# A change to a kernel

A Trainium2 kernel in raw Bass for eight cores. Each change is traced through the code before it is run; then its result is given, and at the end why.

## The inputs

From the reference program:

~~~python
kernel_name = 'mk_seq_postln_d1_jaxref_1024_97fcf8'
~~~

The reference program's inputs, by name, type and shape, before any split over the cores:

~~~text
L0_attn_x: float32 [16, 4096, 1024]
L0_attn_W_in: float32 [2048, 1024]
L0_attn_W_state: float32 [128, 1024]
L0_attn_W_dt: float32 [128, 1024]
L0_attn_b_dt: float32 [128]
L0_attn_A_log: float32 [128]
L0_attn_W_C: float32 [1024, 128]
L0_attn_D: float32 [1024]
L0_attn_W_out: float32 [1024, 1024]
L0_ffn_w1: float32 [4096, 1024]
L0_ffn_b1: float32 [4096]
L0_ffn_w2: float32 [1024, 4096]
L0_ffn_b2: float32 [1024]
~~~

## The kernel

This version passes the check below. Parts that the changes do not touch are left out, as marked.

~~~python
import contextlib
import numpy as np
import concourse.bass as bass
import concourse.mybir as mybir
from concourse.bass_utils import run_bass_kernel_spmd
F32 = mybir.dt.float32
BF16 = mybir.dt.bfloat16
F16 = mybir.dt.float16
AF = mybir.ActivationFunctionType
ALU = mybir.AluOpType
D = 1024
DC = 8
NST = 128
HID = 4096
L = 4096
NTOK = 2 * L
TA = 512
NT = NTOK // TA
NBLK = NTOK // 128
NS = NTOK // 1024
NG = 16
NB = NS * NG
NC = NTOK // 256
RES = 6
FOFF = 1536.0
EPS = 1e-5
DT_MAX = 10.0
DT_V = float(np.log(np.expm1(DT_MAX)))
RATE_EPS = 1e-4
SLOT = 7168
B3 = 4 * (NT - 2)
def ring(b):
    return (b % 3, b // 3) if b < B3 else (b % 2, (B3 + 2 - b % 2) // 3 + (b - B3) // 2)
def stored(n, i):
    return 16 * sum(1 for b in range(n) if ring(b)[0] == i)
def storedq(n, i):
    return 16 * sum(1 for b in range(8, n) if ring(b)[0] == i)
def prior(b):
    return max([c for c in range(b) if ring(c)[0] == ring(b)[0]], default=-1)
def regrouped(s):
    return 256 * ((s + 1) // 2)
A11, A12, A22, S1, S2, S3, S4 = range(7)
B11, B21, B22, T1, T2, T3, T4 = range(7)
def build_nc():
    nc = bass.Bass("TRN2", target_bir_lowering=False)
    xfm = nc.dram_tensor("xfm", [NT, 128, DC, TA], F32, kind="ExternalInput").ap()
    xtm = nc.dram_tensor("xtm", [NTOK, D], F32, kind="ExternalInput").ap()
    wu_d = nc.dram_tensor("wu_d", [128, DC, D], F32, kind="ExternalInput").ap()
    wsd_d = nc.dram_tensor("wsd_d", [128, DC, 256], F32, kind="ExternalInput").ap()
    wg_d = nc.dram_tensor("wg_d", [2, 128, DC, 512], F32, kind="ExternalInput").ap()
    wc_d = nc.dram_tensor("wc_d", [NST, D], F32, kind="ExternalInput").ap()
    wo_d = nc.dram_tensor("wo_d", [128, DC, D], F32, kind="ExternalInput").ap()
    w1_d = nc.dram_tensor("w1_d", [NG, 128, 4, 512], F32, kind="ExternalInput").ap()
    w2_d = nc.dram_tensor("w2_d", [2 * NG, 128, 4, 256], F32, kind="ExternalInput").ap()
    vecs = nc.dram_tensor("vecs", [128, 64], F32, kind="ExternalInput").ap()
    out_d = nc.dram_tensor("out_d", [NTOK, D], F32, kind="ExternalOutput").ap()
    x1s = nc.dram_tensor("x1s", [NTOK, D], BF16, kind="Internal").ap()
    xqs = nc.dram_tensor("xqs", [NTOK, D], F16, kind="Internal").ap()
    w1s = nc.dram_tensor("w1s", [NG, 128, 7 * 512], F16, kind="Internal").ap()
    w2s = nc.dram_tensor("w2s", [2 * NG, 128, 7 * 256], F16, kind="Internal").ap()
    xq0 = nc.dram_tensor("xq0", [128, 2, DC, TA], F16, kind="Internal").ap()
    hqs = nc.dram_tensor("hqs", [NC, 128, NG, 512], F16, kind="Internal").ap()
    b2s = nc.dram_tensor("b2s", [128, 8], BF16, kind="Internal").ap()
    CONST = 16512
    W = CONST + 1312
    ACT0 = W + NG * SLOT
    TOP = 229344
    def sb(name, shape, dtype, at):
        n = 1
        for s in shape[1:]:
            n *= s
        n *= 4 if dtype == F32 else 2
        assert at % 32 == 0 and at + n <= TOP, (name, at, n)
        return nc.alloc_sbuf_tensor_at(name, shape, dtype, offset=at)
# ... lines 75 to 96 left out
    n16 = sb("n16", [128, 2, 4], F32, CONST + 1056)
    w1w = [sb(f"w1w{g}", [128, 7, 4, 128], F16, W + g * SLOT) for g in range(NG)]
    w2w = [sb(f"w2w{p}", [128, 2, 7, 256], F16, W + p * SLOT) for p in range(NG)]
    SL = W + RES * SLOT
# ... lines 101 to 131 left out
    snc = sb("snc", [128, 512], F32, ACT0 + 71680)
    hqt = [sb(f"hqt{i}", [128, 4, 2, 256], F16, ACT0 + 73728 + i * 4096) for i in range(3)]
    w2f = sb("w2f", [128, 4, 256], F32, ACT0 + 86016)
    w2o = sb("w2o", [128, 8, 256], F16, ACT0 + 90112)
    hr = [sb(f"hr{i}", [128, NG, 2, 256], F16, ACT0 + i * 32768) for i in range(2)]
# ... lines 137 to 144 left out
    def halves(bank):
        return bank.rearrange("p (a b) -> p a b", b=256)
    with contextlib.ExitStack() as stk:
        en = stk.enter_context
        ps = [en(nc.psum_tensor(f"ps{i}", [128, 512], F32)) for i in range(8)]
        sem = {}
        for name in (
            "d_vec", "d_wu", "d_wg0", "d_wg1", "d_wc", "d_wo", "d_xb0", "d_xb1", "d_xb2", "d_xt0", "d_xt1", "d_xt2",
            "d_w1", "d_w1s", "d_x1s0", "d_x1s1", "d_x1s2", "d_xqs0", "d_xqs1", "d_xqs2", "d_b2s",
            "m_mm", "bt_mm", "dt_mm", "wo_mm", "g_mm", "y_mm",
            "const", "nrate", "bqa", "bqb", "bq", "m_cp", "vm", "cc", "scan", "hbv", "r1v", "smv", "mnv", "mqv", "varv",
            "nmv", "ln1", "ztv", "zv", "w1c", "w1q", "w1d",
            "rate1", "rate", "ex", "sp", "decv", "sqv", "lnvv", "rsdv", "silu", "t16v", "x1v", "w1a",
            "d_raw0", "d_raw1", "d_rg0", "d_rg1", "d_xq00", "d_xq01", "rk0", "rq0", "tp0", "rs", "tp", "d_hq0", "d_hq1", "d_hq2", "d_w2", "d_w2s",
            "p1", "p2", "p3", "p4", "p5", "p6", "p7",
            "sa", "sb", "sc", "c21", "w2a", "c11", "c12", "c22", "ka", "hqv", "rk", "tc", "w2c", "w2q", "w2t",
            "d_hr0", "d_hr1", "d_x1l", "d_b2r", "d_out0", "d_out1", "d_out2",
            "q1", "q2", "q3", "q4", "q5", "q6", "q7",
            "qa", "qb", "qc", "k11", "k12", "k21", "k22", "sct", "bn2", "ag2", "rc2", "ln2",
            "sd2", "ob", "obd", "xi",
        ):
            sem[name] = en(nc.semaphore(name))
        for g in range(RES, NG):
            sem[f"d_w1r{g}"] = en(nc.semaphore(f"d_w1r{g}"))
        for p in range(NG):
            sem[f"d_w2r{p}"] = en(nc.semaphore(f"d_w2r{p}"))
        block = en(nc.Block())
        @block.tensor
        def _(E):
# ... lines 174 to 192 left out
            for t in range(-1, NT + 1):
# ... lines 194 to 209 left out
                if t == NT - 1:
                    E.wait_ge(sem["zv"], 8 * t)
                    E.wait_ge(sem["hbv"], t + 1)
                    for j in range(DC):
# ... lines 214 to 225 left out
                        else:
                            E.wait_ge(sem["r1v"], 8 * u + j)
                        E.matmul(ps[2 + (16 * u + 9 + 2 * j) % 3][:, :], wc[:, j * 128:(j + 1) * 128],
                                 hb[t % 2][:], start=True, stop=True).then_inc(sem["y_mm"], 1)
                elif t >= 1:
# ... lines 231 to 234 left out
                    for j in range(DC):
                        if j >= 3:
                            E.wait_ge(sem["r1v"], 8 * u + j - 2)
                        elif u < NT - 1:
                            E.wait_ge(sem["ztv"], 8 * u + 6 + j)
                        elif j == 1:
                            E.wait_ge(sem["r1v"], 8 * u)
                        else:
                            E.wait_ge(sem["ztv"], 8 * u + 7 + j // 2)
# ... lines 244 to 249 left out
                if 0 <= t < NT - 1:
                    lag = 3 if t == 0 else 1
                    for e in range(DC + lag):
# ... lines 253 to 259 left out
                        if e >= lag:
# ... lines 261 to 267 left out
                            elif t >= 1:
                                E.wait_ge(sem["r1v"], 8 * u + 6 + y)
                            E.matmul(ps[2 + (16 * t + y) % 3][:, :], wc[:, y * 128:(y + 1) * 128],
                                     hb[t % 2][:], start=True, stop=True).then_inc(sem["y_mm"], 1)
            E.wait_ge(sem["cc"], NT)
            E.wait_ge(sem["silu"], 8 * NT)
            for n in range(NB + 1):
                s, g = n // NG, n % NG
                if n < NB:
                    w, rw, tw = w1w[g], raw[s % 2], tt[s % 2]
                    X, Y, Z = ps[n % 2], ps[6 + n % 2], ps[5 - n % 2]
                    if n == 0:
# ... lines 280 to 282 left out
                    if s == 0 and g >= RES:
                        E.wait_ge(sem[f"d_w1r{g}"], 16)
                    elif s == 0:
                        E.wait_ge(sem["w1d"], 4 * g + 4)
                    if n >= 2:
                        E.wait_ge(sem["c21"], n - 1)
                    for k in range(4):
                        mm = E.matmul(X[:, :], w[:, A11, k, :], rw[:, 0, k, :],
                                      start=(k == 0), stop=False, skip_group_check=True)
                    mm.then_inc(sem["p1"], 1)
                    if n >= 2:
                        E.wait_ge(sem["c11"], n - 1)
# ... lines 295 to 298 left out
                if n >= 1:
                    s0, g0 = (n - 1) // NG, (n - 1) % NG
                    w0, rw0, tw0 = w1w[g0], raw[s0 % 2], tt[s0 % 2]
                    X0, Z0 = ps[(n - 1) % 2], ps[5 - (n - 1) % 2]
                    if g0 == 0:
                        E.wait_ge(sem["tc"], 4 * s0 + 4)
                    E.wait_ge(sem["sc"], n)
                    for k in range(4):
                        mm = E.matmul(X0[:, :], w0[:, A22, k, :], tw0[:, 3, k, :],
                                      start=False, stop=(k == 3), skip_group_check=True)
                    mm.then_inc(sem["p4"], 1)
                if n < NB:
                    if g == 0:
                        E.wait_ge(sem["tc"], 4 * s + 2)
# ... lines 313 to 317 left out
                if n >= 1:
# ... lines 319 to 322 left out
                    mm.then_inc(sem["p3"], 1)
                if n < NB:
                    if n >= 2:
                        E.wait_ge(sem["c12"], n - 1)
                    elif n == 1:
                        E.wait_ge(sem["r1v"], 2 * NBLK - 1)
                    for k in range(4):
                        mm = E.matmul(Z[:, :], w[:, S1, k, :], tw[:, 0, k, :],
# ... lines 331 to 339 left out
            for n in range(NC + 1):
                if n < NC:
                    hw, sw = hr[n % 2], hs[n % 2]
                    X, Y, Z = ps[n % 2], ps[6 + n % 2], ps[5 - n % 2]
# ... lines 344 to 346 left out
                    else:
                        E.wait_ge(sem["c21"], NB - 1 + n)
                    for p in range(NG - 2 if n == 0 else NG):
                        if n == 0:
# ... lines 351 to 368 left out
                if n < NC:
                    if n >= 2:
                        E.wait_ge(sem["k11"], n - 1)
                    else:
                        E.wait_ge(sem["c11"], NB - 1 + n)
                    for p in range(NG):
                        if n == 0 and p == NG - 2:
                            for p1 in range(NG - 2, NG):
                                E.wait_ge(sem[f"d_w2r{p1}"], 32)
                                mm = E.matmul(halves(X), hw[:, p1, 0, 0:128], w2w[p1][:, :, B11, :],
                                              start=False, stop=False, skip_group_check=True)
                            mm.then_inc(sem["q1"], 1)
# ... lines 381 to 391 left out
                    else:
                        E.wait_ge(sem["c12"], NB - 1 + n)
                    for p in range(NG):
                        mm = E.matmul(halves(Z), sw[:, 0, p, :], w2w[p][:, :, T1, :],
# ... lines 396 to 403 left out
        def _(E):
# ... lines 405 to 433 left out
            def round_block(b):
                tb = t16[ring(b)[0]]
                E.wait_ge(sem["t16v"], b + 1)
                E.tensor_scalar(out=tb[:], in0=tb[:], scalar1=FOFF - 128.0, scalar2=FOFF + 127.0,
                                op0=ALU.max, op1=ALU.min).then_inc(sem["rk0"], 1)
                E.wait_ge(sem["rk0"], b + 1)
                E.tensor_scalar(out=tb[:], in0=tb[:], scalar1=FOFF, scalar2=None,
                                op0=ALU.subtract, op1=ALU.bypass).then_inc(sem["rq0"], 1)
                E.wait_ge(sem["rq0"], b + 1)
                E.transpose(ht[b // 4][:, :, b % 4, :], tb.rearrange("p (f j) -> p f j", f=32)
                            ).then_inc(sem["tp0"], 1)
            for t in range(-1, NT + 1):
# ... lines 446 to 461 left out
                g = t - 1
                wd = w1w[g].rearrange("p a k c -> p a (k c)") if 0 <= g < RES else w1o
                for j in range(DC):
                    if 0 <= u < NT:
# ... lines 466 to 473 left out
                        E.scalar_tensor_tensor(out=r1[b % 4][:, eh * 512:(eh + 1) * 512], in0=ps[2 + q % 3][:, :],
                                               scalar=1.0, in1=xt[b % 3][:, eh * 512:(eh + 1) * 512],
                                               op0=ALU.mult, op1=ALU.add,
                                               accum_out=sm[:, u % 2, m, eh:eh + 1]).then_inc(sem["r1v"], 1)
                    if t == NT - 1:
                        i = 8 * t + j
# ... lines 480 to 557 left out
                for e in range(DC + 1):
# ... lines 559 to 576 left out
                    if e == 3 and 0 <= u < NT - 1:
                        E.wait_ge(sem["r1v"], 8 * u + 8)
                        E.tensor_tensor(out=msq[:], in0=sm[:, u % 2, :, 0], in1=sm[:, u % 2, :, 1],
                                        op=ALU.add).then_inc(sem["smv"], 1)
# ... lines 581 to 593 left out
            E.wait_ge(sem["w1d"], 4 * NG)
            for n in range(NB + 1):
                s, g = n // NG, n % NG
                if n < NB:
                    E.wait_ge(sem["sa"], n + 1)
                    E.wait_ge(sem["p2"], n + 1)
                    if n >= 3:
                        E.wait_ge(sem[f"d_hq{n % 3}"], 16 * (n // 3))
                    E.tensor_tensor(out=hqt[n % 3][:, 0:2, 0, :], in0=halves(ps[6 + n % 2]), in1=halves(sna),
                                    op=ALU.add).then_inc(sem["c11"], 1)
                if n == 1:
                    E.wait_ge(sem["r1v"], 2 * NBLK)
                    E.tensor_tensor(out=msq[:], in0=sm[:, 1, :, 0], in1=sm[:, 1, :, 1],
                                    op=ALU.add).then_inc(sem["smv"], 1)
# ... lines 608 to 649 left out
                for i in range(8):
                    if n < NB and s + 1 < NS and g == (9 + i // 2 if s == 0 else 4 + i):
                        if i == 0 and s == 0:
                            E.wait_ge(sem["t16v"], NBLK)
                        elif i == 0:
                            E.wait_ge(sem["p4"], NG * s)
# ... lines 656 to 659 left out
                for i in range(8):
                    if n < NB and s + 1 < NS and g == (4 if s == 0 else 3) + i:
                        if i == 0:
                            E.wait_ge(sem[f"d_raw{(s + 1) % 2}"], 16 * ((s + 1) // 2 + 1))
# ... lines 664 to 666 left out
                for i in range(4):
                    s1 = 1 if n in (NG - 1, NG) else s + 1
                    if n < NB and s1 < NS and n == (NG - 1 + i // 2 if s1 == 1 else NG * s1 - 2 + i // 2):
                        rw, tw = raw[s1 % 2], tt[s1 % 2]
                        E.wait_ge(sem[f"d_rg{s1 % 2}"], regrouped(s1))
# ... lines 672 to 679 left out
                if n >= 1:
                    E.wait_ge(sem["p3"], n)
                    E.tensor_tensor(out=hqt[(n - 1) % 3][:, 2:4, 0, :], in0=halves(ps[5 - (n - 1) % 2]),
                                    in1=halves(snb[(n - 1) % 2]), op=ALU.add).then_inc(sem["c12"], 1)
                    E.wait_ge(sem["c12"], n)
                    E.wait_ge(sem["c21"], n)
                    E.tensor_scalar(out=hqt[(n - 1) % 3][:], in0=hqt[(n - 1) % 3][:], scalar1=FOFF,
                                    scalar2=FOFF + 127.0, op0=ALU.max, op1=ALU.min).then_inc(sem["ka"], 1)
                    E.wait_ge(sem["ka"], n)
                    E.tensor_scalar(out=hqt[(n - 1) % 3][:], in0=hqt[(n - 1) % 3][:], scalar1=FOFF,
                                    scalar2=None, op0=ALU.subtract, op1=ALU.bypass).then_inc(sem["hqv"], 1)
                if n < NB:
                    E.wait_ge(sem["sc"], n + 1)
                    E.wait_ge(sem["p5"], n + 1)
                    E.tensor_tensor(out=hqt[n % 3][:, 2:4, 1, :], in0=halves(ps[5 - n % 2]), in1=halves(snc),
                                    op=ALU.add).then_inc(sem["c22"], 1)
            E.wait_ge(sem["p4"], NG * (NS - 1))
# ... lines 697 to 712 left out
            for n in range(NC + 1):
# ... lines 714 to 787 left out
                if n < NC:
# ... lines 789 to 793 left out
                    if n + 1 < NC:
# ... lines 795 to 797 left out
                        else:
                            E.wait_ge(sem["p4"], NB)
                        E.tensor_tensor(out=sw[:, 0], in0=hw[:, :, 0, 128:256], in1=hw[:, :, 1, 128:256],
                                        op=ALU.add).then_inc(sem["sct"], 1)
# ... lines 802 to 820 left out
        def _(E):
# ... lines 822 to 827 left out
            for t in range(-2, NT + 1):
                a, v = t + 1, t - 2
                for m in range(-1, 4):
# ... lines 831 to 840 left out
                    if v >= 0 and m == -1:
                        E.wait_ge(sem["varv"], v + 1)
                        E.activation(out=lnv[:], in_=var[:], func=AF.Ln,
                                     bias=c_eps[:]).then_inc(sem["lnvv"], 1)
                        E.wait_ge(sem["lnvv"], v + 1)
                        E.activation(out=rsd[:, v % 2, :], in_=lnv[:], func=AF.Exp, scale=-0.5
                                     ).then_inc(sem["rsdv"], 1)
                    elif v >= 0:
                        b = 4 * v + m
                        i, used = ring(b)
                        E.wait_ge(sem["nmv"], v + 1)
                        E.wait_ge(sem[f"d_x1s{i}"], 16 * used)
                        E.activation(out=x1st[i][:], in_=r1[b % 4][:], func=AF.Identity,
                                     scale=rsd[:, v % 2, m:m + 1], bias=nmr[:, v % 2, m:m + 1]
                                     ).then_inc(sem["x1v"], 1)
                        E.wait_ge(sem["ln1"], v + 1)
                        if 0 <= prior(b) < 8:
                            E.wait_ge(sem["tp0"], prior(b) + 1)
                        elif prior(b) >= 8:
                            E.wait_ge(sem[f"d_xqs{i}"], storedq(b, i))
                        E.activation(out=t16[i][:], in_=r1[b % 4][:], func=AF.Identity,
                                     scale=r16[:, v % 2, m:m + 1], bias=n16[:, v % 2, m:m + 1]
                                     ).then_inc(sem["t16v"], 1)
                for e in range(DC):
                    if e >= 0 and t != -1 and max(a, 0) < NT:
                        i = 8 * max(a, 0) + e
                        E.wait_ge(sem["g_mm"], i + 1)
                        if i >= 12:
                            E.wait_ge(sem["ztv"], i - 11)
                        E.activation(out=sg[i % 12][:], in_=ps[5 + i % 3][:, :], func=AF.Silu
                                     ).then_inc(sem["silu"], 1)
                    if 0 <= t - 1 < NT - 1 and e < 4:
                        b = 4 * (t - 1) + e
                        E.wait_ge(sem["r1v"], 2 * b + 2)
                        if b >= 1:
                            E.wait_ge(sem["sqv"], b)
                        E.activation(out=sq[:], in_=r1[b % 4][:], func=AF.Square,
                                     accum_out=ssq[:, (t - 1) % 2, e:e + 1]).then_inc(sem["sqv"], 1)
                    if e == (DC - 1 if t == 0 else 5) and 0 <= t < NT:
                        E.wait_ge(sem["d_w1"], 16 * (t + 1))
                        if t >= 1:
                            E.wait_ge(sem["w1d"], 4 * t)
                        E.activation(out=w1h[:], in_=w1f[:], func=AF.Identity, scale=64.0,
                                     bias=c_off[:]).then_inc(sem["w1a"], 1)
            E.wait_ge(sem["w1d"], 4 * NG)
            E.wait_ge(sem["bq"], 1)
            for n in range(NB + 1):
                s, g, g0 = n // NG, n % NG, (n - 1) % NG
                if n < NB:
                    E.wait_ge(sem["p1"], n + 1)
                    if n >= 1:
                        E.wait_ge(sem["c11"], n)
                    E.activation(out=sna[:], in_=ps[n % 2][:, :], func=AF.Identity,
                                 bias=b1o[:, g:g + 1]).then_inc(sem["sa"], 1)
                    if n < 2:
                        m = 2 * n
                        b = 4 * (NT - 1) + m
                        E.wait_ge(sem["r1v"], 2 * b + 2)
                        E.wait_ge(sem["sqv"], b)
                        E.activation(out=sq[:], in_=r1[b % 4][:], func=AF.Square,
                                     accum_out=ssq[:, 1, m:m + 1]).then_inc(sem["sqv"], 1)
                    if 4 <= n < 8:
                        m = n - 4
                        b = 4 * (NT - 1) + m
                        i, used = ring(b)
                        E.wait_ge(sem["nmv"], NT)
                        E.wait_ge(sem[f"d_x1s{i}"], 16 * used)
                        E.activation(out=x1st[i][:], in_=r1[b % 4][:], func=AF.Identity,
                                     scale=rsd[:, 1, m:m + 1], bias=nmr[:, 1, m:m + 1]).then_inc(sem["x1v"], 1)
                for c in range(8):
                    if n < NB and s + 1 < NS and g == (8 + c // 2 if s == 0 else 3 + c):
                        E.wait_ge(sem["rk"], 8 * s + c + 1)
                        E.activation(out=rawg[(s + 1) % 2][:, c, :], in_=rawg[(s + 1) % 2][:, c, :],
                                     func=AF.Identity, bias=c_sub[:]).then_inc(sem["rs"], 1)
                if n >= 1:
                    E.wait_ge(sem["p4"], n)
                    if n >= 4:
                        E.wait_ge(sem[f"d_hq{(n - 1) % 3}"], 16 * ((n - 1) // 3))
                    if n == 1:
                        E.wait_ge(sem["d_w1s"], 16 * (NG - RES))
                    E.activation(out=hqt[(n - 1) % 3][:, 0:2, 1, :], in_=halves(ps[(n - 1) % 2]),
                                 func=AF.Identity, bias=b1o[:, 16 + g0:17 + g0]).then_inc(sem["c21"], 1)
                if n < NB:
                    E.wait_ge(sem["p6"], n + 1)
                    if n >= 2:
                        E.wait_ge(sem["c12"], n - 1)
                    E.activation(out=snb[n % 2][:], in_=ps[n % 2][:, :], func=AF.Identity,
                                 bias=b1o[:, g:g + 1]).then_inc(sem["sb"], 1)
                    if n < 2:
                        E.wait_ge(sem["r1v"], 2 * b + 4)
                        E.wait_ge(sem["sqv"], b + 1)
                        E.activation(out=sq[:], in_=r1[(b + 1) % 4][:], func=AF.Square,
                                     accum_out=ssq[:, 1, m + 1:m + 2]).then_inc(sem["sqv"], 1)
                    if 4 <= n < 8:
                        E.wait_ge(sem["ln1"], NT)
                        E.wait_ge(sem[f"d_xqs{i}"], storedq(b, i))
                        E.activation(out=t16[i][:], in_=r1[b % 4][:], func=AF.Identity,
                                     scale=r16[:, 1, m:m + 1], bias=n16[:, 1, m:m + 1]).then_inc(sem["t16v"], 1)
                    if n == 2:
                        E.wait_ge(sem["varv"], NT)
                        E.activation(out=lnv[:], in_=var[:], func=AF.Ln,
                                     bias=c_eps[:]).then_inc(sem["lnvv"], 1)
                        E.wait_ge(sem["lnvv"], NT)
                        E.activation(out=rsd[:, 1, :], in_=lnv[:], func=AF.Exp, scale=-0.5
                                     ).then_inc(sem["rsdv"], 1)
                    j = (n - 10) // 3
                    if n >= 10 and (n - 10) % 3 == 0 and j < 2 * NG:
                        E.wait_ge(sem["d_w2"], 16 * (j + 1))
                        if j == 0:
                            E.wait_ge(sem["d_xqs0"], storedq(NBLK, 0))
                            E.wait_ge(sem["d_xqs1"], storedq(NBLK, 1))
                        else:
                            E.wait_ge(sem["d_w2s"], 16 * j)
                        E.activation(out=w2o[:, 0:4, :], in_=w2f[:], func=AF.Identity, scale=64.0,
                                     bias=c_off[:]).then_inc(sem["w2a"], 1)
                    E.wait_ge(sem["p7"], n + 1)
                    if n >= 1:
                        E.wait_ge(sem["c22"], n)
                    E.activation(out=snc[:], in_=ps[n % 2][:, :], func=AF.Identity,
                                 bias=b1o[:, 16 + g:17 + g]).then_inc(sem["sc"], 1)
            for n in range(NC - 1):
                E.wait_ge(sem["ag2"], 2 * n + 2)
                E.activation(out=rsd[:, n % 2, 0:2], in_=mv[:, n % 2, 0:2, 1], func=AF.Sqrt,
                             bias=c_eps[:]).then_inc(sem["sd2"], 1)
                E.wait_ge(sem["ln2"], n + 1)
                for blk in range(2):
                    E.activation(out=r2[n % 3][:, blk, :], in_=r2[n % 3][:, blk, :], func=AF.Identity,
                                 scale=r16[:, n % 2, blk:blk + 1], bias=nmr[:, n % 2, blk:blk + 1]
                                 ).then_inc(sem["ob"], 1)
                E.wait_ge(sem["ob"], 2 * n + 2)
                for q in range(4):
                    E.dma_start(out=out_g[n // 4, n % 4, q], in_=r2[n % 3][q * 32:(q + 1) * 32]
                                ).then_inc(sem[f"d_out{n % 3}"], 16)
            n = NC - 1
            for blk in (1, 0):
                E.wait_ge(sem["ag2"], 2 * NC - blk)
                E.activation(out=rsd[:, n % 2, blk:blk + 1], in_=mv[:, n % 2, blk, 1:2], func=AF.Sqrt,
                             bias=c_eps[:]).then_inc(sem["sd2"], 1)
                E.wait_ge(sem["ln2"], NC + 1 - blk)
                c0 = 512 * (1 - blk)
                E.activation(out=r2[n % 3][:, blk, c0:], in_=r2[n % 3][:, blk, c0:], func=AF.Identity,
                             scale=r16[:, n % 2, blk:blk + 1], bias=nmr[:, n % 2, blk:blk + 1]
                             ).then_inc(sem["ob"], 1)
                E.wait_ge(sem["ob"], 2 * NC - blk)
                if blk == 0:
                    E.wait_ge(sem["obd"], 1)
                for q in range(4):
                    E.dma_start(out=out_g[n // 4, n % 4, q, :, blk, :], in_=r2[n % 3][q * 32:(q + 1) * 32, blk, :]
                                ).then_inc(sem[f"d_out{n % 3}"], 16)
            for i in range(3):
                E.wait_ge(sem[f"d_out{i}"], 64 * ((NC - i + 2) // 3 + (1 if i == n % 3 else 0)))
        @block.gpsimd
        def _(E):
            E.dma_start(out=xb[0][:], in_=xfm[0]).then_inc(sem["d_xb0"], 16)
            for i in range(2):
                E.dma_start(out=wg[:, :, i * 512:(i + 1) * 512], in_=wg_d[i]).then_inc(sem[f"d_wg{i}"], 16)
            E.dma_start(out=wsd[:], in_=wsd_d[:]).then_inc(sem["d_wu"], 16)
            E.dma_start(out=wu[:], in_=wu_d[:]).then_inc(sem["d_wu"], 16)
            E.dma_start(out=xb[1][:], in_=xfm[1]).then_inc(sem["d_xb1"], 16)
            E.dma_start(out=wc[:], in_=wc_d[:]).then_inc(sem["d_wc"], 16)
            E.dma_start(out=wo[:], in_=wo_d[:]).then_inc(sem["d_wo"], 16)
            E.dma_start(out=xb[2][:], in_=xfm[2]).then_inc(sem["d_xb2"], 16)
            for t in range(NT - 3):
                E.wait_ge(sem["zv"], 8 * t + 8)
                E.wait_ge(sem["g_mm"], 8 * t + 8)
                E.wait_ge(sem["bt_mm"], t + 1)
                E.dma_start(out=xb[t % 3][:], in_=xfm[t + 3]).then_inc(sem[f"d_xb{t % 3}"], 16)
            E.wait_ge(sem["y_mm"], 8 * NT)
            E.wait_ge(sem["zv"], 8 * NT)
            E.wait_ge(sem["d_w1s"], 16 * (12 - RES))
            for g in (8, 9, 6, 7, 10, 11, 12, 13, 14, 15):
                if g == 9:
                    E.wait_ge(sem["wo_mm"], 2 * NBLK - 4)
                if g == 6:
                    E.wait_ge(sem["wo_mm"], 2 * NBLK)
                    E.wait_ge(sem["d_w1s"], 16 * (NG - RES))
                if g >= 10:
                    E.wait_ge(sem["p1"], g - 9)
                if g == 10:
                    E.wait_ge(sem["d_x1s2"], stored(NBLK, 2))
                    E.wait_ge(sem["d_xqs2"], storedq(NBLK, 2))
                E.dma_start(out=w1w[g].rearrange("p a k c -> p a (k c)"), in_=w1s[g]
                            ).then_inc(sem[f"d_w1r{g}"], 16)
            for i in range(3):
                E.wait_ge(sem[f"d_x1s{i}"], stored(NBLK, i))
                E.wait_ge(sem[f"d_xqs{i}"], storedq(NBLK, i))
            E.wait_ge(sem["r1v"], 2 * NBLK)
            E.dma_start(out=w2f[:], in_=w2_d[0]).then_inc(sem["d_w2"], 16)
            for n in range(10, NB):
                j = (n - 10) // 3
                if j < 2 * NG and (n - 10) % 3 == 1 and j + 1 < 2 * NG:
                    E.wait_ge(sem["w2a"], j + 1)
                    E.dma_start(out=w2f[:], in_=w2_d[j + 1]).then_inc(sem["d_w2"], 16)
                if j < 2 * NG and (n - 10) % 3 == 2:
                    E.wait_ge(sem["w2t"], 4 * j + 4)
                    E.dma_start(out=w2s[j], in_=w2o[:, 1:8, :].rearrange("p a c -> p (a c)")
                                ).then_inc(sem["d_w2s"], 16)
            E.wait_ge(sem["d_b2r"], 16)
            for n in range(NC):
                E.wait_ge(sem["d_x1l"], 64 * (n + 1))
                if n == 0:
                    E.wait_ge(sem["c12"], NB)
                    E.wait_ge(sem["c22"], NB)
                if n == 1:
                    E.wait_ge(sem["d_hq0"], 16 * ((NB + 2) // 3))
                    E.wait_ge(sem["d_hq1"], 16 * ((NB + 1) // 3))
                if n == 2:
                    E.wait_ge(sem["d_hq2"], 16 * (NB // 3))
                if n >= 3:
                    E.wait_ge(sem[f"d_out{n % 3}"], 64 * (n // 3))
                for blk in range(2):
                    E.tensor_tensor(out=r2[n % 3][:, blk, :], in0=x1l[:, blk, :], in1=b2r[:],
                                    op=ALU.add).then_inc(sem["xi"], 1)
        @block.sync
        def _(E):
            E.dma_start(out=vec[:], in_=vecs[:]).then_inc(sem["d_vec"], 16)
            E.wait_ge(sem["bq"], 2)
            E.dma_start(out=b2s[:], in_=b2b[:]).then_inc(sem["d_b2s"], 16)
            E.wait_ge(sem["d_xb1"], 16)
            for b in range(3):
                E.dma_start(out=xt[b][:], in_=xtm[b * 128:(b + 1) * 128, :]).then_inc(sem[f"d_xt{b}"], 16)
            for t in range(NT + 1):
                u = t - 1
                if t < NT:
                    if t >= 1:
                        E.wait_ge(sem["w1a"], t)
                    E.dma_start(out=w1f[:], in_=w1_d[t]).then_inc(sem["d_w1"], 16)
                for m in range(4):
                    if u >= 1:
                        b = 4 * (u - 1) + m
                        i = ring(b)[0]
                        E.wait_ge(sem["x1v"], b + 1)
                        E.dma_start(out=x1s[b * 128:(b + 1) * 128, :], in_=x1st[i][:]
                                    ).then_inc(sem[f"d_x1s{i}"], 16)
                        if b >= 8:
                            E.wait_ge(sem["t16v"], b + 1)
                            E.dma_start(out=xqs[b * 128:(b + 1) * 128, :], in_=t16[i][:]
                                        ).then_inc(sem[f"d_xqs{i}"], 16)
                    if t in (3, 4):
                        E.wait_ge(sem["tp0"], 4 * (t - 2))
                        c0 = (m % 2) * 256 + (t - 3) * 128
                        for q in range(4):
                            E.dma_start(out=xq0[q * 32:(q + 1) * 32, m // 2, :, c0:c0 + 128],
                                        in_=ht[t - 3][m * 32:(m + 1) * 32].rearrange(
                                            "p (k q) g j -> p q k (g j)", q=4)[:, q]).then_inc(sem[f"d_xq0{t - 3}"], 16)
                    b = 4 * u + m
                    if u >= 0 and b + 3 < NBLK:
                        E.wait_ge(sem["r1v"], 2 * b + 2)
                        E.dma_start(out=xt[b % 3][:], in_=xtm[(b + 3) * 128:(b + 4) * 128, :]
                                    ).then_inc(sem[f"d_xt{b % 3}"], 16)
                if RES <= u < NT:
                    E.wait_ge(sem["w1d"], 4 * t)
                    E.dma_start(out=w1s[u], in_=w1o.rearrange("p a c -> p (a c)")).then_inc(sem["d_w1s"], 16)
                if t == NT - 2:
                    E.wait_ge(sem["g_mm"], 8 * (NT - 1))
                    E.wait_ge(sem["bt_mm"], NT - 1)
                    E.wait_ge(sem["zv"], 8 * (NT - 1))
                    E.wait_ge(sem["d_xq00"], 256)
                    E.wait_ge(sem["d_xq01"], 256)
                    E.dma_start(out=raw[0][:], in_=xq0[:]).then_inc(sem["d_raw0"], 16)
            for n in range(NB + 1):
                s, g = n // NG, n % NG
                if n >= 1:
                    s0, g0 = (n - 1) // NG, (n - 1) % NG
                    E.wait_ge(sem["hqv"], n)
                    E.dma_start(out=hqs[4 * s0:4 * s0 + 4, :, g0, :].rearrange("q p c -> p q c"),
                                in_=hqt[(n - 1) % 3].rearrange("p q a c -> p q (a c)")
                                ).then_inc(sem[f"d_hq{(n - 1) % 3}"], 16)
                if n == 9:
                    E.wait_ge(sem["d_b2s"], 16)
                    E.wait_ge(sem["sqv"], 4 * NT)
                    E.dma_start(out=b2r[:], in_=b2s.rearrange("p j -> (p j)").rearrange("(o e) -> o e", o=1)
                                .broadcast_to([128, D])).then_inc(sem["d_b2r"], 16)
                if 5 <= n < 9:
                    b = 4 * (NT - 1) + n - 5
                    i = ring(b)[0]
                    E.wait_ge(sem["x1v"], b + 1)
                    E.dma_start(out=x1s[b * 128:(b + 1) * 128, :], in_=x1st[i][:]
                                ).then_inc(sem[f"d_x1s{i}"], 16)
                    E.wait_ge(sem["t16v"], b + 1)
                    E.dma_start(out=xqs[b * 128:(b + 1) * 128, :], in_=t16[i][:]
                                ).then_inc(sem[f"d_xqs{i}"], 16)
                if g == 1 and s + 1 < NS:
                    if s >= 1:
                        E.wait_ge(sem["p3"], NG * s)
                    else:
                        E.wait_ge(sem["r1v"], 2 * NBLK)
                        E.wait_ge(sem["zv"], 8 * NT)
                    for i in range(3):
                        E.wait_ge(sem[f"d_xqs{i}"], storedq(8 * (s + 2), i))
                    E.dma_start(out=rawg[(s + 1) % 2], in_=xqs[(s + 1) * 1024:(s + 2) * 1024, :]
                                .rearrange("(g p) e -> p g e", p=128)).then_inc(sem[f"d_raw{(s + 1) % 2}"], 16)
                if s + 1 < NS and g in ((13,) if s == 0 else (12, 13)):
                    E.wait_ge(sem["tp"], 8 * (s + 1))
                    for tb in (range(4) if s == 0 else (0, 1) if g == 12 else (2, 3)):
                        for q in range(4):
                            c0 = (tb % 2) * 256
                            E.dma_start(out=raw[(s + 1) % 2][q * 32:(q + 1) * 32, tb // 2, :, c0:c0 + 256],
                                        in_=ttg[(s + 1) % 2][tb * 32:(tb + 1) * 32].rearrange(
                                            "p (k q) g j -> p q k (g j)", q=4)[:, q]
                                        ).then_inc(sem[f"d_rg{(s + 1) % 2}"], 16)
                if s >= NS - 1 and n >= NG * (NS - 1) + 1:
                    p = n - NG * (NS - 1) - 1
                    if p == 0:
                        E.wait_ge(sem["p3"], NG * (NS - 1))
                        E.wait_ge(sem["d_w2s"], 16 * 2 * NG)
                        for i in range(3):
                            E.wait_ge(sem[f"d_hq{i}"], 16 * ((NB - NG + 2 - i) // 3))
                        E.dma_start(out=hr[0].rearrange("p a h c -> p a (h c)"), in_=hqs[0]
                                    ).then_inc(sem["d_hr0"], 16)
                        for q in range(4):
                            E.dma_start(out=x1l[q * 32:(q + 1) * 32], in_=x1s_g[0, 0, q]
                                        ).then_inc(sem["d_x1l"], 16)
                    E.wait_ge(sem["p3"], n)
                    for q in range(2):
                        E.dma_start(out=w2w[p][:, q].rearrange("p a c -> p (a c)"), in_=w2s[2 * p + q]
                                    ).then_inc(sem[f"d_w2r{p}"], 16)
            for i in range(3):
                E.wait_ge(sem[f"d_hq{i}"], 16 * ((NB + 2 - i) // 3))
            for n in range(1, NC):
                if n >= 2:
                    E.wait_ge(sem["q4"], n - 1)
                    E.wait_ge(sem["sct"], 4 * (n - 1))
                E.dma_start(out=hr[n % 2].rearrange("p a h c -> p a (h c)"), in_=hqs[n]
                            ).then_inc(sem[f"d_hr{n % 2}"], 16)
                E.wait_ge(sem["xi"], 2 * n)
                for q in range(4):
                    E.dma_start(out=x1l[q * 32:(q + 1) * 32], in_=x1s_g[n // 4, n % 4, q]
                                ).then_inc(sem["d_x1l"], 16)
    return nc
_NC_CACHE = {}
def _get_nc():
    if "nc" not in _NC_CACHE:
        _NC_CACHE["nc"] = build_nc()
    return _NC_CACHE["nc"]
def kernel(L0_attn_x, L0_attn_W_in, L0_attn_W_state, L0_attn_W_dt, L0_attn_b_dt,
           L0_attn_A_log, L0_attn_W_C, L0_attn_D, L0_attn_W_out,
           L0_ffn_w1, L0_ffn_b1, L0_ffn_w2, L0_ffn_b2):
    x = np.asarray(L0_attn_x, np.float32)
    B, Lq, Dm = x.shape
    assert (B, Lq, Dm) == (16, L, D)
    def chunks(m):
        return np.ascontiguousarray(m.reshape(-1, 128, m.shape[1]).transpose(1, 0, 2))
    w_in = np.asarray(L0_attn_W_in, np.float32)
    wu = chunks(w_in[:D])
    wgt = chunks(np.ascontiguousarray(w_in[D:].T))
    wgt = np.ascontiguousarray(wgt.reshape(128, DC, 2, 512).transpose(2, 0, 1, 3))
    wsd = chunks(np.concatenate([np.asarray(L0_attn_W_state, np.float32).T,
                                 np.asarray(L0_attn_W_dt, np.float32).T], axis=1))
    wct = np.ascontiguousarray(np.asarray(L0_attn_W_C, np.float32).T)
    wot = chunks(np.ascontiguousarray(np.asarray(L0_attn_W_out, np.float32).T))
    w1t = np.asarray(L0_ffn_w1, np.float32).T.reshape(2, 4, 128, 2, NG, 128)
    quads = [w1t[0, :, :, 0], w1t[1, :, :, 0], w1t[1, :, :, 1], w1t[0, :, :, 1]]
    w1a = np.ascontiguousarray(np.stack([q.transpose(2, 1, 0, 3) for q in quads], axis=2)
                               ).reshape(NG, 128, 4, 512)
    w2t = np.asarray(L0_ffn_w2, np.float32).T.reshape(2, NG, 128, 2, 2, 256)
    quads = [w2t[0, :, :, 1], w2t[0, :, :, 0], w2t[1, :, :, 0], w2t[1, :, :, 1]]
    w2a = np.ascontiguousarray(np.stack([q.transpose(0, 2, 1, 3) for q in quads], axis=3)
                               ).reshape(2 * NG, 128, 4, 256)
    vecs = np.zeros((128, 64), np.float32)
    vecs[:, 0] = np.asarray(L0_attn_b_dt, np.float32)
    vecs[:, 1] = np.asarray(L0_attn_A_log, np.float32)
    vecs[:, 2:10] = np.asarray(L0_attn_D, np.float32).reshape(8, 128).T
    vecs[:, 10:42] = np.asarray(L0_ffn_b1, np.float32).reshape(32, 128).T
    vecs[:, 42:50] = np.asarray(L0_ffn_b2, np.float32).reshape(128, 8)
    nc = _get_nc()
    in_maps = []
    for c in range(8):
        xc = np.ascontiguousarray(x[2 * c:2 * c + 2].reshape(NTOK, D))
        xf = np.ascontiguousarray(xc.reshape(NT, TA, DC, 128).transpose(0, 3, 2, 1))
        in_maps.append({
            "xfm": xf, "xtm": xc, "wu_d": wu, "wsd_d": wsd, "wg_d": wgt, "wc_d": wct, "wo_d": wot,
            "w1_d": w1a, "w2_d": w2a, "vecs": vecs,
        })
    res = run_bass_kernel_spmd(nc, in_maps, core_ids=list(range(8)))
    out = np.empty((16, L, D), np.float32)
    for c in range(8):
        out[2 * c:2 * c + 2] = np.asarray(res.results[c]["out_d"], np.float32).reshape(2, L, D)
    return out
~~~

## The check

Each version is built for the chip and then run in the instruction-level simulator with its race detector on. The run must end, and the outputs must be finite and agree with the reference within bounds. A version can fail by a data race, a semaphore race, a deadlock, NaN or inf, wrong values, a read of memory that it has not written, or a refusal by the build. The simulator fills memory that was never written with NaN and refuses most reads of bytes that still belong to an earlier tile.

## Change 1, to the kernel above

~~~diff
--- before.py
+++ after.py
@@ -1008,25 +1008,39 @@
             E.wait_ge(sem["y_mm"], 8 * NT)
             E.wait_ge(sem["zv"], 8 * NT)
             E.wait_ge(sem["d_w1s"], 16 * (12 - RES))
-            for g in (8, 9, 6, 7, 10, 11, 12, 13, 14, 15):
+            for g in (8, 9, 6, 7):
                 if g == 9:
                     E.wait_ge(sem["wo_mm"], 2 * NBLK - 4)
                 if g == 6:
                     E.wait_ge(sem["wo_mm"], 2 * NBLK)
                     E.wait_ge(sem["d_w1s"], 16 * (NG - RES))
-                if g >= 10:
-                    E.wait_ge(sem["p1"], g - 9)
                 if g == 10:
                     E.wait_ge(sem["d_x1s2"], stored(NBLK, 2))
                     E.wait_ge(sem["d_xqs2"], storedq(NBLK, 2))
                 E.dma_start(out=w1w[g].rearrange("p a k c -> p a (k c)"), in_=w1s[g]
                             ).then_inc(sem[f"d_w1r{g}"], 16)
-            for i in range(3):
-                E.wait_ge(sem[f"d_x1s{i}"], stored(NBLK, i))
-                E.wait_ge(sem[f"d_xqs{i}"], storedq(NBLK, i))
-            E.wait_ge(sem["r1v"], 2 * NBLK)
-            E.dma_start(out=w2f[:], in_=w2_d[0]).then_inc(sem["d_w2"], 16)
-            for n in range(10, NB):
+            for n in range(NB + 1):
+                if n < 6:
+                    if n == 0:
+                        E.wait_ge(sem["d_x1s2"], stored(NBLK, 2))
+                        E.wait_ge(sem["d_xqs2"], storedq(NBLK, 2))
+                    E.wait_ge(sem["p1"], n + 1)
+                    E.dma_start(out=w1w[10 + n].rearrange("p a k c -> p a (k c)"), in_=w1s[10 + n]
+                                ).then_inc(sem[f"d_w1r{10 + n}"], 16)
+                if n >= 1:
+                    s0, g0 = (n - 1) // NG, (n - 1) % NG
+                    E.wait_ge(sem["hqv"], n)
+                    E.dma_start(out=hqs[4 * s0:4 * s0 + 4, :, g0, :].rearrange("q p c -> p q c"),
+                                in_=hqt[(n - 1) % 3].rearrange("p q a c -> p q (a c)")
+                                ).then_inc(sem[f"d_hq{(n - 1) % 3}"], 16)
+                if n == 10:
+                    for i in range(3):
+                        E.wait_ge(sem[f"d_x1s{i}"], stored(NBLK, i))
+                        E.wait_ge(sem[f"d_xqs{i}"], storedq(NBLK, i))
+                    E.wait_ge(sem["r1v"], 2 * NBLK)
+                    E.dma_start(out=w2f[:], in_=w2_d[0]).then_inc(sem["d_w2"], 16)
+                if n < 10:
+                    continue
                 j = (n - 10) // 3
                 if j < 2 * NG and (n - 10) % 3 == 1 and j + 1 < 2 * NG:
                     E.wait_ge(sem["w2a"], j + 1)
@@ -1100,12 +1114,6 @@
                     E.dma_start(out=raw[0][:], in_=xq0[:]).then_inc(sem["d_raw0"], 16)
             for n in range(NB + 1):
                 s, g = n // NG, n % NG
-                if n >= 1:
-                    s0, g0 = (n - 1) // NG, (n - 1) % NG
-                    E.wait_ge(sem["hqv"], n)
-                    E.dma_start(out=hqs[4 * s0:4 * s0 + 4, :, g0, :].rearrange("q p c -> p q c"),
-                                in_=hqt[(n - 1) % 3].rearrange("p q a c -> p q (a c)")
-                                ).then_inc(sem[f"d_hq{(n - 1) % 3}"], 16)
                 if n == 9:
                     E.wait_ge(sem["d_b2s"], 16)
                     E.wait_ge(sem["sqv"], 4 * NT)
~~~

### Trace

1. The diff, hunk by hunk.
   - Pool, hunk 1: the g loop shrinks to `(8, 9, 6, 7)`, and the w1w[10..15] loads move into a new `for n in range(NB + 1)`. That loop also issues the hqs stores (from hqt[0..2], waiting hqv, incrementing d_hq0..2). The w2f start moves to n == 10, and the w2 traffic follows.
   - Sync, hunk 2: the hqs store and its `E.wait_ge(sem["hqv"], n)` are removed. The other sync work in that loop keeps its place but loses that pacing.

2. Constants: NTOK = 8192, NT = 16, NBLK = 64, NS = 8, NB = 128, NC = 32, B3 = 56. Ring 2 is used only for b < 56, last b = 53.

3. Does the first Pool trip hang? At n = 0 it waits `stored(NBLK, 2)` and `storedq(NBLK, 2)`. Block 53 is 4*(u-1)+m with u = 14, so sync issues it at t = 15, before sync's own n loop. ACT made it at v = 13. Nothing in the FFN phase is needed. Then `E.wait_ge(sem["p1"], n + 1)` is 1 for g = 10; the old form gave g - 9 = 1. At n = 5, p1 >= 6 with g = 15, and the old value was 6. The thresholds agree. The remaining `if g == 10` in the short loop is dead text.

4. Do these p1 waits circle with hqt reuse? PE's p1 at n = 5 needs c21 >= 4 and c11 >= 4 is asked after it. c21 number 4 is hqt index 3, which waits d_hq0 >= 16, that is store 0, issued by Pool at n = 1 after p1 >= 2 and hqv >= 1. Pool n = 5 comes after stores 0 to 3. PE reads w1w[10] only at n = 10, and Pool sends it at n = 0; w1w[15] goes at Pool n = 5, needing only hqv >= 4 passed. No circle.

5. Middle trip n = 10. Pool waits hqv >= 10, stores index 9, then waits all d_x1s and d_xqs totals and r1v >= 128, then loads w2f. The last x1 and xq blocks are sent by sync at n = 5 to 8, on x1v and t16v produced by ACT at n = 4 to 7. ACT's n = 7 needs hqt stores up to index 3. That closes.

   ACT at n = 10 produces c21 number 10 before it reaches the d_w2 wait, and PE's p4 for index 9 needs `sc` >= 10, made by ACT at n = 9. So printed code lets hqv reach 10 without w2f. One question remains: whether Vector waits for w2a inside left-out lines 608 to 649 at n = 10, ahead of hqv 10. Those lines are left out and decide nothing here.

6. Trips 11 to 15. Pool n = 11 stores index 10 and then waits w2a >= 1, which ACT makes at n = 10 after the load. Pool n = 12 stores index 11 and then waits w2t >= 4. Could that block a store that w2t needs?
   - In the unchanged code ACT at n = 13 waits d_w2s >= 16 before its `sc`, and Vector's c22 at n = 13 waits sc >= 14. So w2t 4 must come on Vector before that c22.
   - Vector up to there needs d_hq only for hqt indices 12 and 13, stores 9 and 10, already sent at Pool n = 10 and 11.
   - Index 15 needs store 12 (Pool n = 13), after the w2t wait, which is met by then.

   The same offsets hold for every j. The last j = 31 runs at n = 103 to 105.

7. Last trip, n = 128: p1 branch off, hqv >= 128, store index 127 on d_hq1; j = 39 is past 32. Totals are 43, 43 and 42 stores, matching Pool's later waits 16*43, 16*43, 16*42 and sync's `(NB + 2 - i) // 3`.

8. Is d_hq a semaphore race on its new queue? Only Pool's stores raise it. Store k+3 follows hqv k+4, whose c11 waited `16 * (n // 3)`, so store k has fully landed. One DMA per semaphore is in flight; the Trainium skill's DMA page asks for exactly that, since two in flight on one semaphore can fill each other's count.

   Sync at n = 113 waits 38, 37 and 37 stores, exactly the indices below 112. hr[0] reads hqs[0], written by indices 0 to 15, so that read is ordered by completion, and the later hr loads wait for the totals.

9. Is the operand legal on Pool? The store is F16 SBUF to F16 DRAM with partitions in dim 0 of hqt, no cast, no PSUM. Per partition there are four 1024-byte runs. A plain copy from GpSimd is ordinary SWDGE. DVE port locking costs time only.

10. What did the removed hqv wait protect on sync?
    - n = 1, the rawg[1] load: hqv >= 1 also implied c21 >= 1 and so ACT's `d_w1s` wait at n = 1, covering the DMA reads of w1o. The load still waits r1v >= 128 and zv >= 128 explicitly, but not d_w1s. A clash needs w1o to overlap rawg[1]; their addresses are in lines 101 to 131, left out.
    - n = 9, b2r: sqv >= 64 stays, and sync has already passed t16v >= 64 at n = 8, so the r1 readers and the sq writers are done.
    - n = 16s+1, s >= 1: `p3 >= NG * s` is after every PE read of stage s-1. Vector's reads of that raw lie before tc, which PE waited for.
    - Regroups wait tp; w2w[p] waits p3 >= n, the last PE reader of w1w[p].
    - n = 113, hr[0] and x1l: p3 >= 112, all w2s stores and the d_hq counts (hence hqv 112) remain. The address of x1l is left out.

11. Does sync running ahead cause a hang? Each remaining sync wait is on compute progress or its own earlier DMAs; losing a wait adds none.

12. Weighing. No printed line shows a fault: thresholds, store counts and slot reuse hold, and Pool's new order has no visible cycle. The riskiest access is sync's rawg[1] load at n = 1, now ordered by `E.wait_ge(sem["r1v"], 2 * NBLK)` and the zv wait alone; a data race there on the unseen layout is the main remaining risk, a cycle through unseen w2 code on Vector at n = 10 the next. The forecast is that the version passes.

Verdict before the run: it passes the check (chance of passing: 68 in 100).

### Result

The version passed the check. It also gave the right result on a Trainium2 chip.

## Why change 1 passed

A near version deadlocked:

~~~text
DeadlockException: Deadlock detected!
simulate(): machine quiescent with 5 timeline(s) still parked — deadlock:
  Core 0: PL is stuck at I-20402 (EventSemaphore, just before kernel.py:1028): d_xqs2 (Sem119) is 256 and must be >= 288. Everything found on this core that adds to it has run; SP I-21351 (DMACopy, kernel.py:1091) is the last in program order.
  Core 0: SP is stuck at I-21394 (EventSemaphore, just before kernel.py:1126): x1v (Sem159) is 60 and must be >= 61. ACT I-18277 (Activation, kernel.py:908) would add 1, but comes 4 instructions after I-18273, where ACT is stuck; 3 more instructions would add to it.
[cut]
~~~

From that version to this one:

~~~diff
--- before.py
+++ after.py
@@ -1024,5 +1024,5 @@
                     if n == 0:
                         E.wait_ge(sem["d_x1s2"], stored(NBLK, 2))
-                        E.wait_ge(sem["d_xqs2"], stored(NBLK, 2))
+                        E.wait_ge(sem["d_xqs2"], storedq(NBLK, 2))
                     E.wait_ge(sem["p1"], n + 1)
                     E.dma_start(out=w1w[10 + n].rearrange("p a k c -> p a (k c)"), in_=w1s[10 + n]
~~~

The code decides it: a semaphore wait must ask for a total its increments can reach. Pool's n == 0 trip now stands ahead of every hqs store, so an unreachable count there stops the store stream too.

`ring(b)` gives 2 only for b < 56 with b % 3 == 2: b = 2 to 53, 18 blocks. `stored(NBLK, 2)` is 288, right for `d_x1s2`. Sync sends ring 2's xqs blocks only under `if b >= 8`: 16 blocks, so `d_xqs2` ends at 256, which is `storedq(NBLK, 2)`.

The near version asked `stored`; its message shows Pool at 256 needing 288 with every increment spent. Likely chain, the message being cut: no store 0, so Vector's c11 at n = 3 waits for `d_hq0`, ACT at n = 4 waits for `c11`, four instructions before its x1v write, and sync waits for x1v 61.

With 256 the wait is met by DMAs sync issues before its n loop, and no cycle appears in the printed lines. Store k+3 follows hqv k+4, whose c11 waited for store k to land, so each `d_hq` semaphore has one store in flight.

The same two waits stood in the passing kernel under `if g == 10`, with `storedq` there too.

The trace in hindsight. The forecast was right. Step 3 decided it by placing ring 2's last block, 53, before sync's n loop, but it never counted 18 blocks against 16, so the one-name fault of the near version went untested.

False: step 4, "needing only hqv >= 4 passed": trip n = 5 also waits `p1` >= 6. Step 11, "compute progress or its own earlier DMAs": at n = 113 sync waits `d_w2s` and `d_hq0..2`, which Pool's DMAs now raise, and after its loop it waits the `d_hq` totals. Step 12, "and the zv wait alone": the rawg[1] load also waits `d_xqs0..2` for 48, 32 and 48.

Step 6 guessed that w2t is Vector's, and step 10 rested on left-out Vector lines and addresses. The pass shows no w2 cycle and no race reported on w1o against rawg[1] or on x1l in the simulator; the chip run shows only a right result.

To carry over. When semaphore waits move to the head of a queue that now also carries a store stream, recount each threshold against the increments that exist, here 16 xqs copies against 18 x1s copies on the same ring slot.
